# A change to a kernel

A Trainium2 kernel in raw Bass. Each change is traced through the code before it is run; then its result is given, and at the end why.

## The inputs

From the reference program:

~~~python
kernel_name = 'mk_metaformer_d1_conv_nchw256_225dac'
_drawn_inputs = setup_inputs
def setup_inputs(seed: int = 0):
    np.random.seed(seed)
    _w = jnp.asarray
    def _rec_inputs():
        import jax
        import jax.numpy as jnp
        _gk = jax.random.key(seed)
        x = -0.000125 + 0.9999 * jax.random.normal(jax.random.fold_in(_gk, 1), (32, 256, 64, 64), jnp.float32)
        return x
    x = _rec_inputs()
    def _L0_conv_setup():
        import jax, jax.numpy as jnp
        import numpy as np
        K = 2
        LAMBDA_ALPHA = 1.0
        LAMBDA_BETA = 0.5
        key = jax.random.key(seed)
        k1, k2, k3, k4, k5 = jax.random.split(key, 5)
        bs, C, H, W = (32, 256, 64, 64)
        R = 8
        hid = C // R
        x = jax.random.normal(k1, (bs, C, H, W), dtype=jnp.float32)
        w1 = jax.random.normal(k2, (hid, C), dtype=jnp.float32) * 0.05
        b1 = jnp.zeros((hid,), dtype=jnp.float32)
        w2 = jax.random.normal(k3, (K, 2 * C, hid), dtype=jnp.float32) * 0.05
        b2 = jax.random.normal(k4, (K, 2 * C), dtype=jnp.float32) * 0.05
        return {'x': x, 'w1': w1, 'b1': b1, 'w2': w2, 'b2': b2}
    _L0_conv_all = _L0_conv_setup()
    _L0_conv_in = {k: v for k, v in _L0_conv_all.items() if k in ('w1', 'b1', 'w2', 'b2', )}
    del _L0_conv_all
    def _L0_ffn_setup():
        import jax, jax.numpy as jnp
        import numpy as np
        B, S, D = (8, 4096, 256)
        H = 4 * D
        CAPACITY = 0.5
        key = jax.random.key(seed)
        ks = jax.random.split(key, 6)
        x = jax.random.normal(ks[0], (B, S, D), dtype=jnp.float32)
        attention_mask = jnp.zeros((B, 1, 1, S), dtype=jnp.float32)
        wr = jax.random.normal(ks[1], (D, 1), dtype=jnp.float32) * 0.02
        br = jnp.zeros((1,), dtype=jnp.float32)
        w1 = jax.random.normal(ks[2], (D, H), dtype=jnp.float32) * 0.02
        b1 = jnp.zeros((H,), dtype=jnp.float32)
        w2 = jax.random.normal(ks[3], (H, D), dtype=jnp.float32) * 0.02
        b2 = jnp.zeros((D,), dtype=jnp.float32)
        return {'x': x, 'attention_mask': attention_mask, 'wr': wr, 'br': br, 'w1': w1, 'b1': b1, 'w2': w2, 'b2': b2}
    _L0_ffn_all = _L0_ffn_setup()
    _L0_ffn_in = {k: v for k, v in _L0_ffn_all.items() if k in ('attention_mask', 'wr', 'br', 'w1', 'b1', 'w2', 'b2', )}
    del _L0_ffn_all
    return {
        "x": x,
        "L0_conv_w1": _L0_conv_in["w1"],
        "L0_conv_b1": _L0_conv_in["b1"],
        "L0_conv_w2": _L0_conv_in["w2"],
        "L0_conv_b2": _L0_conv_in["b2"],
        "L0_ffn_attention_mask": _L0_ffn_in["attention_mask"],
        "L0_ffn_wr": _L0_ffn_in["wr"],
        "L0_ffn_br": _L0_ffn_in["br"],
        "L0_ffn_w1": _L0_ffn_in["w1"],
        "L0_ffn_b1": _L0_ffn_in["b1"],
        "L0_ffn_w2": _L0_ffn_in["w2"],
        "L0_ffn_b2": _L0_ffn_in["b2"],
    }
def setup_inputs(seed=0):
    import zlib
    import numpy as np
    out = dict(_drawn_inputs(seed))
    spreads = {'L0_conv_b1': (0.0, 0.8), 'L0_ffn_b1': (0.0, 0.8), 'L0_ffn_b2': (0.0, 0.8)}
    factors = {'L0_conv_w1': 8.0,
     'L0_conv_w2': 8.0,
     'L0_conv_b2': 4.316,
     'L0_ffn_wr': 5.84,
     'L0_ffn_w1': 6.815,
     'L0_ffn_w2': 6.354}
    for name, (base, spread) in spreads.items():
        noise = np.random.default_rng([zlib.crc32(name.encode()), seed]).standard_normal(out[name].shape)
        drawn = base * np.exp(spread * noise) if base else spread * noise
        out[name] = jnp.asarray(drawn.astype(out[name].dtype))
    for name, factor in factors.items():
        out[name] = (out[name] * factor).astype(out[name].dtype)
    return out
~~~

## The kernel

This version passes the check below. Parts that the changes do not touch are left out, as marked.

~~~python
from contextlib import ExitStack
from concourse import mybir
from concourse.bass import IndirectOffsetOnAxis
ALU = mybir.AluOpType
ACT = mybir.ActivationFunctionType
F32 = mybir.dt.float32
F32R = mybir.dt.float32r
BF16 = mybir.dt.bfloat16
I32 = mybir.dt.int32
U32 = mybir.dt.uint32
AX_X = mybir.AxisListType.X
P = 128
DMA = 16
LAG = 3
G_RING = 2
HI_RING = 4
LO_RING = 3
AUX = 3
TURN = 3
X_RING = 4
EXTRA = 4
EPS_C = 1e-6
EPS_T = 1e-5
AT = dict(LT=-92.5, LTd=2, N1=-88, N1d=2, N1M=-72.5, NORM=-70.5, NORMd=1.5, SUM=-58, SE=-57.5,
          CV=-54, N2=-52.5, CVd=2.5, LX=-61, N2M=-33.5, TK=-31, TKd=1.4, ZS=-31.5, ZSd=1.5, RANK=-19.8,
          SC=-17.5, SCd=1.0)
def plan(chunks, fchunks, steps):
    slots = {e: [[] for _ in range(2 * steps)] for e in ("SP", "POOL", "PE", "ACT", "DVE")}
    def put(stage, k, **at):
        for engine, step in at.items():
            periods, slot = divmod(int(round(2 * step)), 2 * steps)
            slots[engine][slot].append((stage, -periods, k))
    hb = steps // fchunks
# ... lines 34 to 64 left out
    for i in range(2):
        put("N1M", i, DVE=AT["N1M"] + 0.5 * i)
    for k in range(chunks):
        t = AT["NORM"] + AT["NORMd"] * k
# ... lines 69 to 76 left out
    return slots
def bank_uses(plan_, steps, offsets):
    uses = []
    for slot in range(2 * steps):
        for job in plan_["PE"][slot]:
            if job[1] in offsets and job[0] in ("XT", "YT", "N2", "CV", "NORM", "RANK1"):
                uses += [job + (h,) for h in range(2)]
            elif job[1] in offsets and job[0] == "TK":
                uses.append(job + (0,))
    return uses
def metaformer_kernel(nc, x, x_tokens, conv_w1, conv_b1, conv_w2, conv_b2, router_w, router_b, ffn_w1, ffn_b1,
                      ffn_w2, ffn_b2, consts, out):
    IMAGES, C, TOKENS = x.shape
    H = ffn_w1.shape[1]
    HALVES = C // P
    BLOCKS = TOKENS // P
    CHUNK = 512
    CHUNKS = TOKENS // CHUNK
    SLOTS = TOKENS // 2
    CHOSEN = SLOTS - 1
    FCHUNKS = SLOTS // CHUNK
    HB = H // P
    STEPS = FCHUNKS * HB
    KGROUPS = 4
    DIGITS = 15
    ROUNDS = 8
    ROWS = IMAGES * TOKENS
    OFFSET, SCALE, WEIGHT, ROW_ID = C, C + 1, C + 2, C + 3
    ROW = C + EXTRA
    FULL = (-1, 0, 1, 2, 3)
    AHEAD = max(FULL)
    assert IMAGES > 2 * AHEAD
    PLAN = plan(CHUNKS, FCHUNKS, STEPS)
    xT = x.rearrange("b (h p) t -> b p h t", p=P)
    oT = out.rearrange("(b p j) c -> b p j c", p=P, j=BLOCKS)
    ctx = ExitStack()
    with ctx:
        def sb(name, shape, dt):
            return ctx.enter_context(nc.sbuf_tensor(name, shape, dt))
        def sem(name):
            return ctx.enter_context(nc.semaphore(name))
        X = sb("X", [P, HALVES, X_RING * CHUNK], F32)
        T = [sb(f"T{q}", [P, BLOCKS, ROW], F32) for q in range(TURN)]
# ... lines 120 to 173 left out
        base = [sb(f"base{i}", [P, 1], F32) for i in range(2)]
        above = sb("above", [P, DIGITS, BLOCKS], BF16)
        count = sb("count", [P, DIGITS], BF16)
        junk = sb("junk", [P, DIGITS], F32)
        passed = sb("passed", [P, 1], F32)
        gt_eq = sb("gt_eq", [P, 2, BLOCKS], BF16)
        incl = [sb(f"incl{i}", [P, BLOCKS], F32) for i in range(2)]
        before = [sb(f"before{i}", [P, BLOCKS], F32) for i in range(2)]
        need = sb("need", [P, 1], F32)
        chosen = incl[0]
        ones_row = sb("ones_row", [P, BLOCKS], F32)
        psum = [ctx.enter_context(nc.psum_tensor(f"psum{i}", [P, 512], F32)) for i in range(8)]
        y_ps, h_ps, aux_ps = psum[0:2], psum[2:4], psum[4:4 + AUX]
        gate_ps = psum[7]
        POOL_COL, SE_COL, LOGIT_COL, LINE_COL = 0, 16, 64, 256
        x_table = [nc.dram_tensor(f"x_table{q}", (SLOTS, ROW), F32).ap() for q in range(TURN)]
        s_const = sem("s_const")
        s_met = sem("s_met")
        s_wload = sem("s_wload")
        s_zero = sem("s_zero")
        s_zrow = sem("s_zrow")
        s_wsplit = sem("s_wsplit")
        s_rws = sem("s_rws")
        s_xt = [sem(f"s_xt{k}") for k in range(CHUNKS)]
        s_xin = [sem(f"s_xin{k}") for k in range(X_RING)]
        s_dense = [sem(f"s_dense{k}") for k in range(CHUNKS)]
        s_tok = sem("s_tok")
        s_copied = sem("s_copied")
        s_stat = [sem(f"s_stat{n}") for n in range(2)]
        s_mom = sem("s_mom")
        s_norm = sem("s_norm")
        s_part = sem("s_part")
        s_sums = sem("s_sums")
        s_pool = sem("s_pool")
        s_pooled = sem("s_pooled")
        s_hid = sem("s_hid")
        s_hidr = sem("s_hidr")
        s_hid4 = sem("s_hid4")
        s_se = sem("s_se")
        s_pre = sem("s_pre")
        s_delta = sem("s_delta")
        s_coef = sem("s_coef")
        s_cv = sem("s_cv")
        s_branch = sem("s_branch")
        s_max = sem("s_max")
        s_x2 = sem("s_x2")
        s_logit = sem("s_logit")
        s_line = sem("s_line")
        s_flat = sem("s_flat")
        s_keys = sem("s_keys")
        s_zc = sem("s_zc")
        s_zd = sem("s_zd")
        s_za = sem("s_za")
        s_cnt = sem("s_cnt")
        s_tot = sem("s_tot")
        s_before = sem("s_before")
        s_index = sem("s_index")
        s_scat = sem("s_scat")
        s_rows = [sem(f"s_rows{f}") for f in range(FCHUNKS)]
        s_un = sem("s_un")
        s_xs = sem("s_xs")
        s_xshi = sem("s_xshi")
        s_xslo = sem("s_xslo")
        s_h = sem("s_h")
        s_g = sem("s_g")
        s_ghi = sem("s_ghi")
        s_glo = sem("s_glo")
        s_mm2 = sem("s_mm2")
        s_ychan = sem("s_ychan")
        s_ytok = sem("s_ytok")
        s_y = sem("s_y")
        s_fs = [sem(f"s_fs{f}") for f in range(FCHUNKS)]
        s_chain = sem("s_chain")
        block = ctx.enter_context(nc.Block())
        TAIL = 8
        FIRST_FULL, N_FULL = 1, IMAGES - AHEAD - 1
        class Period:
            def __init__(self, b, q, offsets, before, used):
                self.b, self.q, self.offsets = b, q, offsets
                self.full = offsets == FULL
                self.uses = bank_uses(PLAN, STEPS, offsets)
                self.before = before
                self.used = used
            def image(self, off):
                return self.b + off, (self.q + off) % TURN
            def jobs(self, engine, slot):
                return [job for job in PLAN[engine][slot] if job[1] in self.offsets]
            def tail(self):
                return [(kind, off - 1, k, h) for kind, off, k, h in (self.before + self.uses)[-TAIL:]]
            def index(self, use):
                if use in self.uses:
                    return self.uses.index(use)
                return self.before.index(use) - len(self.before)
            def bank(self, job, h=0):
                return aux_ps[(self.used + self.index(job + (h,))) % AUX]
            def bank_before(self, use):
                n = len(self.before) + self.uses.index(use) - AUX
                return (self.before + self.uses)[n] if n >= 0 else None
        def run(eng, period):
            used, tail = 0, []
            for b, offsets in ((-3, (3,)), (-2, (2, 3)), (-1, (1, 2, 3)), (0, (0, 1, 2, 3))):
                p = Period(b, b % TURN, offsets, tail, used)
                period(p)
                used, tail = used + len(p.uses), p.tail()
            full = Period(None, 0, FULL, tail, used)
            assert full.tail() == tail and len(full.uses) % AUX == 0
            peeled = (N_FULL - 1) % TURN + 1
            for b in range(FIRST_FULL, FIRST_FULL + peeled):
                period(Period(b, b % TURN, FULL, tail, used))
            b0 = FIRST_FULL + peeled
            with eng.Fori(0, (N_FULL - peeled) // TURN) as i:
                for k in range(TURN):
                    b = nc.snap(i * TURN + (b0 + k), engines=[eng.engine], min_val=b0 + k,
                                max_val=FIRST_FULL + N_FULL - 1)
                    period(Period(b, (b0 + k) % TURN, FULL, tail, used))
            last = FIRST_FULL + N_FULL
            for b, offsets in ((last, (-1, 0, 1, 2)), (last + 1, (-1, 0, 1)), (last + 2, (-1, 0)), (last + 3, (-1,))):
                p = Period(b, b % TURN, offsets, tail, used)
                period(p)
                used, tail = used + len(p.uses), p.tail()
        def settled(eng):
            eng.sem_inc(s_met, 1)
        def later(b, least):
            return type(b) is not int or b >= least
        def tokens(k, n=CHUNK):
            return slice(k * n, (k + 1) * n)
        def products(b, s):
            return (HB + 1) * (FCHUNKS * b + s // HB) + s % HB + (2 if s % HB == HB - 1 else 1)
        def place(q, s, ring):
            return (q * STEPS + s) % ring
        stage_area = T[1][:].rearrange("p j c -> p (j c)")
        w1_raw = stage_area[:, 0:HALVES * H].rearrange("p (h m) -> p h m", h=HALVES)
        w2_raw = stage_area[:, HALVES * H:HALVES * H + HB * C].rearrange("p (h c) -> p h c", h=HB)
        ones_sq = stage_area[:, 6 * H:6 * H + P]
        tri_f = stage_area[:, 6 * H + P:6 * H + 2 * P]
        @block.sync
        def _(sp):
            def load_tokens(b, q, k):
                sp.dma_start(T[q][:, 4 * k:4 * k + 4, 0:C], x_tokens[b, :, 4 * k:4 * k + 4, :]).then_inc(s_xt[k], DMA)
            n = 0
            for dst, width in ((ident[:], P), (tri_f, P), (digits[:].rearrange("p k d -> p (k d)"), 4 * DIGITS),
                               (group_mask[:], KGROUPS), (spare[:], EXTRA), (out_row[:], BLOCKS), (pick[:], 4)):
                sp.dma_start(dst, consts[:, n:n + width]).then_inc(s_const, DMA)
                n += width
            for dst, src in ((cw1[:], conv_w1.rearrange("(h p) m -> p h m", p=P)), (cb1[:], conv_b1),
                             (cw2[:], conv_w2), (cb2[:], conv_b2), (rw[:], router_w), (rb[:], router_b),
                             (fb1[:], ffn_b1), (fb2[:], ffn_b2)):
                sp.dma_start(dst, src).then_inc(s_const, DMA)
            sp.dma_start(w1_raw, ffn_w1.rearrange("(h p) m -> p h m", p=P)).then_inc(s_wload, DMA)
            sp.dma_start(w2_raw, ffn_w2.rearrange("(h p) m -> p h m", p=P)).then_inc(s_wload, DMA)
            sp.wait_ge(s_zero, 2)
            sp.wait_ge(s_const, 15 * DMA)
            settled(sp)
            for q in range(TURN):
                sp.dma_start(x_table[q][SLOTS - 1:SLOTS, 0:C], un[0:1, 0, :]).then_inc(s_zrow, DMA)
                sp.dma_start(x_table[q][SLOTS - 1:SLOTS, C:ROW], spare[0:1, :]).then_inc(s_zrow, DMA)
            sp.wait_ge(s_zrow, 2 * TURN * DMA)
            def period(p):
                for slot in range(2 * STEPS):
                    for kind, off, k in p.jobs("SP", slot):
                        b, q = p.image(off)
                        if kind == "LT":
                            if later(b, TURN):
                                if k == 0:
                                    sp.wait_ge(s_scat, DMA * BLOCKS * (b - TURN + 1))
                                    settled(sp)
                                sp.wait_ge(s_dense[k], DMA * (b - TURN + 1))
                                settled(sp)
                            elif b == 1 and k == 0:
                                sp.wait_ge(s_wsplit, 2)
                                settled(sp)
                            load_tokens(b, q, k)
                        elif kind == "LX":
                            if later(b, 1) or k >= X_RING:
                                sp.wait_ge(s_logit, CHUNKS * b + k - X_RING + 1)
                                settled(sp)
                            sp.dma_start(X[:, :, tokens(k % X_RING)], xT[b, :, :, tokens(k)]
                                         ).then_inc(s_xin[k % X_RING], DMA)
                        elif kind == "DO":
                            sp.wait_ge(s_zd if k < CHUNKS // 2 else s_za, CHUNKS // 2 * b + k % (CHUNKS // 2) + 1)
                            settled(sp)
                            sp.dma_start(oT[b, :, 4 * k:4 * k + 4, :], T[q][:, 4 * k:4 * k + 4, 0:C]
                                         ).then_inc(s_dense[k], DMA)
                        elif kind == "RL":
                            if k == 0:
                                sp.wait_ge(s_scat, DMA * BLOCKS * (b + 1))
                                settled(sp)
                            if later(b, 1):
                                sp.wait_ge(s_fs[k], DMA * 4 * b)
                                settled(sp)
                            sp.dma_start(rows[k][:], x_table[q][k * CHUNK:(k + 1) * CHUNK, :]
                                         .rearrange("(p i) c -> p i c", i=4)).then_inc(s_rows[k], DMA)
            run(sp, period)
            for k in range(CHUNKS):
                sp.wait_ge(s_dense[k], DMA * IMAGES)
            for f in range(FCHUNKS):
                sp.wait_ge(s_fs[f], DMA * 4 * IMAGES)
        @block.gpsimd
        def _(pool):
            nc.gpsimd.memset(un[:], 0.0).then_inc(s_zero, 1)
            def stage(p, job):
                kind, off, k = job
                b, q = p.image(off)
                if kind == "SC":
                    if k == 0:
                        pool.wait_ge(s_index, b + 1)
                        settled(pool)
                        pool.wait_ge(s_zd, CHUNKS // 2 * (b + 1))
                        settled(pool)
                    if k >= CHUNKS // 2:
                        pool.wait_ge(s_za, CHUNKS // 2 * b + k - CHUNKS // 2 + 1)
                        settled(pool)
                    for j in range(4 * k, 4 * k + 4):
                        pool.indirect_dma_start(
                            x_table[q], IndirectOffsetOnAxis(ap=index[:, j:j + 1], axis=0), T[q][:, j, :], None,
                            bounds_check=CHOSEN - 1, oob_is_err=False).then_inc(s_scat, DMA)
                elif kind == "FS":
                    if k == 0:
                        for c in range(CHUNKS):
                            pool.wait_ge(s_dense[c], DMA * (b + 1))
                            settled(pool)
                    pool.wait_ge(s_y, 2 * (FCHUNKS * b + k + 1))
                    settled(pool)
                    for i in range(4):
                        row_id = rows[k][:, i, ROW_ID:ROW_ID + 1].bitcast(U32)
                        pool.indirect_dma_start(
                            out, IndirectOffsetOnAxis(ap=row_id, axis=0), rows[k][:, i, 0:C], None,
                            bounds_check=ROWS - 1, oob_is_err=False).then_inc(s_fs[k], DMA)
            def period(p):
                for slot in range(2 * STEPS):
                    for job in p.jobs("POOL", slot):
                        stage(p, job)
            run(pool, period)
        @block.tensor
        def _(pe):
            pe.wait_ge(s_const, DMA * 15)
            pe.wait_ge(s_wsplit, 1)
            for h in range(HALVES):
                rws = nc.tensor.matmul(aux_ps[0][:, 0:1], ones_sq, rw[:, h:h + 1],
                                       start=(h == 0), stop=(h == HALVES - 1))
            rws.then_inc(s_rws, 1)
            def flip_block(out, src, **flags):
                return nc.tensor.matmul(out, src, ident[:], is_transpose=True, skip_group_check=True, **flags)
            def bank_of(p, job, h):
                last = p.bank_before(job + (h,))
                if last is not None:
                    kind, off, k, i = last
                    b = p.b + off
                    if kind == "N2":
                        pe.wait_ge(s_copied, 2 * CHUNKS * b + 2 * k + i + 1)
                    elif kind == "CV":
                        pe.wait_ge(s_max, 2 * CHUNKS * b + 2 * k + i + 1)
                    elif kind == "NORM":
                        pe.wait_ge(s_sums, 2 * b + i + 1)
                    elif kind == "TK":
                        pe.wait_ge(s_cnt, (ROUNDS + 1) * b + k + 2)
                    elif kind == "RANK1":
                        pe.wait_ge(s_before, b + 1)
                    elif kind == "YT":
                        pe.wait_ge(s_y, 2 * FCHUNKS * b + 2 * k + i + 1)
                    else:
                        pe.wait_ge(s_xslo, 2 * FCHUNKS * b + 2 * k + i + 1)
                return p.bank(job, h)
            def flatten(b, k):
                pe.wait_ge(s_flat, CHUNKS * b + k + 1)
                col = LOGIT_COL + 4 * k
                return nc.tensor.matmul(gate_ps[:, col:col + 4], lines[:], pick[:], start=True, stop=True)
            def stage(p, job):
                kind, off, k = job
                b, q = p.image(off)
                if kind == "NORM":
                    for h in range(2):
                        bank = bank_of(p, job, h)
                        for c in range(CHUNKS // 2):
                            chunk = CHUNKS // 2 * h + c
                            pe.wait_ge(s_norm, CHUNKS * b + chunk + 1)
                            for i in range(4):
                                m = nc.tensor.matmul(bank[32 * i:32 * (i + 1), 0:C], ones_c[:],
                                                     T[q][:, 4 * chunk + i, 0:C], start=(c == 0),
                                                     stop=(c == CHUNKS // 2 - 1), tile_position=(0, 32 * i),
                                                     skip_group_check=True)
                        m.then_inc(s_part, 1)
                elif kind == "SUM":
                    pe.wait_ge(s_sums, 2 * (b + 1))
                    if later(b, 1):
                        pe.wait_ge(s_keys, b)
                    for h in range(HALVES):
                        for n in range(2):
                            m = nc.tensor.matmul(gate_ps[:, POOL_COL + h:POOL_COL + h + 1],
                                                 sums[:, n, h * P:(h + 1) * P], ones_f[:, 0:1],
                                                 start=(n == 0), stop=(n == 1))
                    m.then_inc(s_pool, 1)
                elif kind == "SE1":
                    pe.wait_ge(s_pooled, b + 1)
                    for h in range(HALVES):
                        m = nc.tensor.matmul(gate_ps[:, SE_COL:SE_COL + 1], cw1[:, h, :], pooled[:, h:h + 1],
                                             start=(h == 0), stop=(h == HALVES - 1))
                    m.then_inc(s_hid, 1)
                elif kind == "SE2":
                    pe.wait_ge(s_hid4, b + 1)
# ... lines 474 to 533 left out
            def first_product(p, s):
                h, f, bank = s % HB, s // HB, h_ps[s % 2]
                if h == 0:
                    pe.wait_ge(s_xslo, 2 * FCHUNKS * p.b + 2 * f + 2)
                if s >= 2 or -1 in p.offsets:
                    pe.wait_ge(s_g, STEPS * p.b + s - 1)
                n = 0
# ... lines 541 to 546 left out
            def second_product(b, q, s):
                h, f, hi, lo = s % HB, s // HB, g_hi[s % HI_RING], g_lo[place(q, s, LO_RING)]
                pe.wait_ge(s_glo, STEPS * b + s + 1)
                for half in range(HALVES):
                    if h == 0 and (later(b, 1) or f > 0):
                        pe.wait_ge(s_ychan, HALVES * (FCHUNKS * b + f - 1) + half + 1)
                    for n, (w, v) in enumerate(((w2_hi, hi), (w2_hi, lo), (w2_lo, hi))):
                        m = nc.tensor.matmul(y_ps[half][:], w[:, h, half * P:(half + 1) * P], v[:],
                                             start=(h == 0 and n == 0), stop=(h == HB - 1 and n == 2))
                    if half or h == HB - 1:
                        m.then_inc(s_mm2, 1)
            def period(p):
                ffn = 0 in p.offsets
                for s in range(STEPS):
                    if ffn:
                        first_product(p, s)
                    for job in p.jobs("PE", 2 * s):
                        stage(p, job)
                    if s < LAG and -1 in p.offsets:
                        second_product(*p.image(-1), STEPS + s - LAG)
                    if s >= LAG and ffn:
                        second_product(*p.image(0), s - LAG)
                    for job in p.jobs("PE", 2 * s + 1):
# ... lines 570 to 572 left out
        def _(act):
            def stage(p, job):
# ... lines 575 to 623 left out
                elif kind == "YT":
                    if later(b, 1) or k > 0:
                        act.wait_ge(s_ytok, 2 * (FCHUNKS * b + k))
                    if k < FCHUNKS - 1 or not (type(b) is int and b == IMAGES - 1):
                        act.wait_ge(s_xs, 2 * (FCHUNKS * b + k + 2))
                    for h in range(HALVES):
# ... lines 630 to 640 left out
            def period(p):
                ffn = 0 in p.offsets
                for s in range(STEPS):
                    fresh = g[place(p.q, s, G_RING)]
                    if ffn:
                        act.wait_ge(s_h, STEPS * p.b + s + 1)
                        if s >= G_RING or -1 in p.offsets:
                            act.wait_ge(s_glo, STEPS * p.b + s - G_RING + 1)
                        h = s % HB
# ... lines 650 to 658 left out
            act.wait_ge(s_const, DMA * 15)
            act.wait_ge(s_zrow, 2 * TURN * DMA)
            run(act, period)
        @block.vector
        def _(dve):
            chain = {"before": 0, "here": 0}
            def mark(ins):
                chain["here"] += 1
                ins.then_inc(s_chain, 1)
                return chain["before"] + chain["here"]
            def link(ins):
                dve.wait_ge(s_chain, mark(ins))
# ... lines 671 to 681 left out
            link(nc.vector.tensor_scalar(rw_sum[:], aux_ps[0][:, 0:1], -1.0, None, ALU.mult))
            def split_weights():
                dve.wait_ge(s_wload, 2 * DMA)
                nc.vector.tensor_copy(w1_hi[:], w1_raw)
                link(nc.vector.tensor_copy(w2_hi[:], w2_raw))
                nc.vector.tensor_tensor(w1_lo[:], w1_raw, w1_hi[:].bitcast(F32), ALU.subtract)
                link(nc.vector.tensor_tensor(w2_lo[:], w2_raw, w2_hi[:].bitcast(F32), ALU.subtract))
                dve.sem_inc(s_wsplit, 1)
            def newton(n, steps):
                a, v, u, r = norm_tmp[0][:], norm_tmp[2][:], norm_tmp[3][:], rstd[n][:]
                for _ in range(steps):
                    link(nc.vector.tensor_tensor(a, r, r, ALU.mult))
                    link(nc.vector.scalar_tensor_tensor(u, a, -0.5, v, ALU.mult, ALU.mult))
                    link(nc.vector.scalar_tensor_tensor(r, u, 1.5, r, ALU.add, ALU.mult))
            def moments(n, b, eps):
                a, d, v, u = (t[:] for t in norm_tmp)
                m, r, st = mean[n][:], rstd[n][:], stats[n]
                dve.wait_ge(s_stat[n], b + 1)
                nc.vector.tensor_tensor(d, st[:, :, 1], st[:, :, 4], ALU.subtract)
                nc.vector.tensor_tensor(a, st[:, :, 1], st[:, :, 4], ALU.add)
# ... lines 702 to 708 left out
            def digit_found(p, off, b, k):
                counts = p.bank(("TK", off, k))[:, 0:DIGITS]
                dve.wait_ge(s_tot, (ROUNDS + 1) * b + k + 1)
                link(nc.vector.tensor_scalar(junk[:], counts, float(CHOSEN), None, ALU.is_ge, ALU.add,
                                             accum_out=passed[:]))
                link(nc.vector.scalar_tensor_tensor(base[(k + 1) % 2][:], passed[:], 16.0 ** (3 - k % 4),
                                                    base[k % 2][:], ALU.mult, ALU.add))
# ... lines 716 to 734 left out
            def stage(p, job):
                kind, off, k = job
                b, q = p.image(off)
                if kind == "N1":
# ... lines 739 to 741 left out
                    if k == CHUNKS - 1:
                        ins.then_inc(s_stat[0], 1)
                elif kind == "N2":
                    for n in (2 * k, 2 * k + 1):
# ... lines 746 to 748 left out
                    if k == CHUNKS - 1:
                        ins.then_inc(s_stat[1], 1)
                elif kind == "N1M" and k == 0:
                    moments(0, b, EPS_C)
                elif kind == "N1M":
                    newton(0, 2)
                    nc.vector.scalar_tensor_tensor(offset1[:], mean[0][:], -1.0, rstd[0][:],
# ... lines 756 to 770 left out
                    nc.vector.tensor_copy(pooled[:], gate_ps[:, POOL_COL:POOL_COL + HALVES]).then_inc(s_pooled, 1)
                elif kind == "SE2":
                    dve.wait_ge(s_hidr, b + 1)
                    nc.vector.tensor_scalar(hid4[:], group_mask[:], hid[:, 0:1], None, ALU.mult).then_inc(s_hid4, 1)
                elif kind == "SE3":
                    dve.wait_ge(s_se, b + 1)
                    nc.vector.tensor_tensor(
                        pre[:],
                        gate_ps[:, SE_COL + 1:SE_COL + 1 + 2 * KGROUPS].rearrange("p (h k) -> p h k", h=HALVES),
                        cb2[:], ALU.add).then_inc(s_pre, 1)
                elif kind == "SE4":
                    dve.wait_ge(s_delta, b + 1)
                    nc.vector.tensor_scalar(coef[:, :, 0], delta[:, :, 0], 1.0, None, ALU.add)
                    nc.vector.tensor_copy(coef[:, :, 2], delta[:, :, 2])
                    link(nc.vector.tensor_scalar(coef[:, :, 1], delta[:, :, 1], 0.5, 1.0, ALU.mult, ALU.add))
                    nc.vector.scalar_tensor_tensor(coef[:, :, 3], delta[:, :, 3], 0.5, coef[:, :, 1],
                                                   ALU.mult, ALU.subtract).then_inc(s_coef, 1)
                elif kind == "CV":
                    for h in range(HALVES):
                        dve.wait_ge(s_branch, 2 * CHUNKS * b + 2 * k + h + 1)
                        nc.vector.scalar_tensor_tensor(branch[h][:], p.bank(job, h)[:], coef[:, h, 0:1],
                                                       branch[h][:], ALU.mult, ALU.max).then_inc(s_max, 1)
                    dve.wait_ge(s_xin[k % X_RING], DMA * (CHUNKS // X_RING * b + k // X_RING + 1))
                    for h in range(HALVES):
                        at = X[:, h, tokens(k % X_RING)]
                        dve.wait_ge(s_max, 2 * CHUNKS * b + 2 * k + h + 1)
                        nc.vector.scalar_tensor_tensor(at, branch[h][:], coef[:, h, 1:2], at,
                                                       ALU.add, ALU.add).then_inc(s_x2, 1)
                elif kind == "N2M" and k == 0:
                    moments(1, b, EPS_T)
                elif kind == "N2M" and k == 1:
                    newton(1, 2)
                elif kind == "N2M" and k == 2:
                    m, r, inv = mean[1][:], rstd[1][:], norm_tmp[0][:]
                    if later(b, 1):
                        dve.wait_ge(s_zd, CHUNKS // 2 * b)
                        dve.wait_ge(s_za, CHUNKS // 2 * b)
                    nc.vector.scalar_tensor_tensor(z_offset[:], m, -1.0, r, ALU.mult, ALU.mult)
                    link(nc.vector.tensor_scalar(z_scale[:], r, 1.0, None, ALU.add))
                    link(nc.vector.reciprocal(inv, z_scale[:]))
                    link(nc.vector.tensor_tensor(T[q][:, :, SCALE], r, inv, ALU.mult))
                    nc.vector.scalar_tensor_tensor(T[q][:, :, OFFSET], m, -1.0, T[q][:, :, SCALE],
                                                   ALU.mult, ALU.mult).then_inc(s_zc, 1)
                elif kind == "N2M":
                    round_keys(b, q)
                elif kind == "TK":
                    if k:
                        digit_found(p, off, b, k - 1)
                    if k == ROUNDS // 2:
                        nc.vector.tensor_scalar(tmp[1][:], digit_key[:], base[0][:, 0:1], 70000.0,
                                                ALU.is_gt, ALU.mult)
                        link(nc.vector.tensor_scalar(tmp[0][:], digit_key[:], base[0][:, 0:1], None, ALU.is_equal))
                        link(nc.vector.scalar_tensor_tensor(tmp[2][:], key_lo[:], 1.0, tmp[0][:],
                                                            ALU.add, ALU.mult))
                        nc.vector.tensor_tensor(low_key[:], tmp[2][:], tmp[1][:], ALU.add)
                        link(nc.vector.memset(base[0][:], 1.0))
                    src = digit_key if k < ROUNDS // 2 else low_key
                    link(nc.vector.scalar_tensor_tensor(
                        above[:], src[:].unsqueeze(1).to_broadcast([P, DIGITS, BLOCKS]), base[k % 2][:, 0:1],
                        digits[:, k % 4, :].unsqueeze(2).to_broadcast([P, DIGITS, BLOCKS]),
                        ALU.subtract, ALU.is_ge))
                    with nc.allow_low_precision("counts up to 32 are exact in bfloat16"):
                        nc.vector.tensor_reduce(count[:], above[:], AX_X, ALU.add).then_inc(s_cnt, 1)
                elif kind == "RANK1":
                    digit_found(p, off, b, ROUNDS - 1)
                    nc.vector.tensor_scalar(gt_eq[:, 0, :], low_key[:], base[0][:, 0:1], None, ALU.is_gt)
                    nc.vector.tensor_scalar(gt_eq[:, 1, :], low_key[:], base[0][:, 0:1], None,
                                            ALU.is_equal).then_inc(s_cnt, 1)
                elif kind == "RANK2" and k == 0:
                    dve.wait_ge(s_tot, (ROUNDS + 1) * (b + 1))
                    ranks, totals = p.bank(("RANK1", off, 0)), p.bank(("RANK1", off, 0), 1)
                    for i in range(2):
                        n = i * BLOCKS
                        ins = nc.vector.tensor_tensor_scan(incl[i][:], ones_row[:], totals[:, n:n + BLOCKS], 0.0,
                                                           ALU.mult, ALU.add)
                    link(ins)
                    nc.vector.tensor_scalar(need[:], incl[0][:, BLOCKS - 1:BLOCKS], -1.0, float(CHOSEN),
                                            ALU.mult, ALU.add)
                    for i in range(2):
                        n = i * BLOCKS
                        ins = nc.vector.tensor_tensor(tmp[i][:], incl[i][:], totals[:, n:n + BLOCKS], ALU.subtract)
                    link(ins)
                    for i in range(2):
                        n = i * BLOCKS
                        ins = nc.vector.tensor_tensor(before[i][:], tmp[i][:], ranks[:, n:n + BLOCKS], ALU.add)
                    ins.then_inc(s_before, 1)
                    dve.wait_ge(s_before, b + 1)
                elif kind == "RANK2":
                    nc.vector.scalar_tensor_tensor(tmp[0][:], before[1][:], need[:, 0:1], gt_eq[:, 1, :],
                                                   ALU.is_lt, ALU.mult)
                    link(nc.vector.scalar_tensor_tensor(tmp[1][:], before[1][:], need[:, 0:1], before[0][:],
                                                        ALU.min, ALU.add))
                    link(nc.vector.tensor_tensor(chosen[:], tmp[0][:], gt_eq[:, 0, :], ALU.add))
                    link(nc.vector.tensor_scalar(tmp[2][:], chosen[:], -float(TOKENS), float(TOKENS),
                                                 ALU.mult, ALU.add))
                    nc.vector.tensor_copy(T[q][:, :, ROW_ID].bitcast(U32), out_row[:])
                    if later(b, 1):
                        dve.wait_ge(s_scat, DMA * BLOCKS * b)
                    nc.vector.tensor_tensor(index[:], tmp[2][:], tmp[1][:], ALU.add).then_inc(s_index, 1)
                    nc.vector.tensor_scalar(out_row[:], out_row[:], float(TOKENS), None, ALU.add)
                    dve.wait_ge(s_index, b + 1)
                elif kind == "YT":
                    for i in range(2):
                        dve.wait_ge(s_ytok, 2 * (FCHUNKS * b + k) + i + 1)
                        for n in range(2):
                            row = rows[k][:, 2 * i + n, 0:C]
                            ins = nc.vector.scalar_tensor_tensor(
                                row, p.bank(job, i)[:, n * C:(n + 1) * C], rows[k][:, 2 * i + n, WEIGHT:WEIGHT + 1],
                                row, ALU.mult, ALU.add)
                        ins.then_inc(s_y, 1)
                elif kind == "XT":
                    for h in range(HALVES):
                        dve.wait_ge(s_xshi, 2 * FCHUNKS * b + 2 * k + h + 1)
                        nc.vector.tensor_tensor(xs_lo[k % 2][:, h, :], p.bank(job, h)[:],
                                                xs_hi[k % 2][:, h, :].bitcast(F32), ALU.subtract).then_inc(s_xslo, 1)
            def low_half(b, q, s):
                dve.wait_ge(s_ghi, STEPS * b + s + 1)
                if s >= LO_RING:
                    dve.wait_ge(s_mm2, products(b, s - LO_RING))
                elif later(b, 1):
                    dve.wait_ge(s_mm2, products(b - 1, STEPS + s - LO_RING))
                nc.vector.tensor_tensor(g_lo[place(q, s, LO_RING)][:], g[place(q, s, G_RING)][:],
                                        g_hi[s % HI_RING][:].bitcast(F32), ALU.subtract).then_inc(s_glo, 1)
            def period(p):
                if p.full:
                    chain.setdefault("first", chain["before"] + chain["here"])
                    chain["before"] = chain["first"] + chain.get("each", 0) * (p.b - FIRST_FULL)
                    chain["here"] = 0
                elif p.b == FIRST_FULL + N_FULL:
                    chain["before"], chain["here"] = chain["first"] + chain["each"] * N_FULL, 0
                if type(p.b) is int and p.b == -2:
                    split_weights()
                for s in range(STEPS):
                    for job in p.jobs("DVE", 2 * s):
                        stage(p, job)
                    if s == 0 and -1 in p.offsets:
                        low_half(*p.image(-1), STEPS - 1)
                    if s > 0 and 0 in p.offsets:
                        low_half(*p.image(0), s - 1)
                    for job in p.jobs("DVE", 2 * s + 1):
                        stage(p, job)
                if p.full:
                    chain["each"] = chain["here"]
            run(dve, period)
def kernel(x, L0_conv_w1, L0_conv_b1, L0_conv_w2, L0_conv_b2, L0_ffn_attention_mask, L0_ffn_wr, L0_ffn_br,
           L0_ffn_w1, L0_ffn_b1, L0_ffn_w2, L0_ffn_b2):
    import concourse.bacc as bacc
    import numpy as np
    from concourse.bass_utils import run_bass_kernel_spmd
    images, channels, height, width = x.shape
    n_tokens = height * width
    blocks = n_tokens // P
    relu_h = L0_conv_w1.shape[0]
    groups = P // relu_h
    a = {k: np.asarray(v) for k, v in (
        ("w1", L0_conv_w1), ("b1", L0_conv_b1), ("w2", L0_conv_w2), ("b2", L0_conv_b2), ("wr", L0_ffn_wr),
        ("br", L0_ffn_br), ("f1", L0_ffn_w1), ("fb1", L0_ffn_b1), ("f2", L0_ffn_w2), ("fb2", L0_ffn_b2))}
    digits = 15
    last_row = np.zeros((P, EXTRA))
    last_row[:, EXTRA - 1] = 1e9
    consts = np.concatenate([
        np.eye(P), np.triu(np.ones((P, P)), 1),
        np.tile(np.outer([4096, 256, 16, 1], np.arange(1, digits + 1)).reshape(1, -1), (P, 1)),
        np.kron(np.eye(groups), np.ones((relu_h, 1))), last_row,
        np.arange(n_tokens).reshape(P, blocks), np.kron(np.eye(4), np.eye(P // 4)[:, 0:1])], axis=1).astype(np.float32)
    xc = np.asarray(x).reshape(images, channels, n_tokens)
    arrays = {
        "x": xc,
        "x_tokens": xc.reshape(images, channels, blocks, P).transpose(0, 3, 2, 1),
        "conv_w1": np.tile(a["w1"].T, (1, groups)),
        "conv_b1": np.tile(a["b1"], groups)[:, None],
        "conv_w2": a["w2"].reshape(2, channels, 2, relu_h).transpose(0, 2, 3, 1).reshape(P, channels),
        "conv_b2": a["b2"].reshape(2, channels // P, P, 2).transpose(2, 1, 0, 3).reshape(P, -1, groups),
        "router_w": a["wr"].reshape(-1, P).T,
        "router_b": np.tile(a["br"], P)[:, None],
        "ffn_w1": a["f1"],
        "ffn_b1": a["fb1"].reshape(-1, P).T,
        "ffn_w2": a["f2"],
        "ffn_b2": a["fb2"].reshape(-1, P).T,
        "consts": consts,
    }
    arrays = {k: np.ascontiguousarray(v) for k, v in arrays.items()}
    from concourse import mybir as _mybir
    nc = bacc.Bacc("TRN2", target_bir_lowering=False, num_devices=1, dynamic_dma_scratch_size=4096)
    args = {k: nc.dram_tensor(k, v.shape, _mybir.dt.from_np(v.dtype), kind="ExternalInput").ap()
            for k, v in arrays.items()}
    out = nc.dram_tensor("out", (images * n_tokens, channels), F32, kind="ExternalOutput").ap()
    metaformer_kernel(nc, out=out, **args)
    r = run_bass_kernel_spmd(nc, [arrays], core_ids=[0])
    rows = r.results[0]["out"].reshape(images, P, blocks, channels)
    return rows.transpose(0, 3, 2, 1).reshape(images, channels, height, width)
~~~

## The check

Each version is built for the chip and then run in the instruction-level simulator with its race detector on. The run must end, and the outputs must be finite and agree with the reference within bounds. A version can fail by a data race, a semaphore race, a deadlock, NaN or inf, wrong values, a read of memory that it has not written, or a refusal by the build. The simulator fills memory that was never written with NaN and refuses most reads of bytes that still belong to an earlier tile.

## Change 1, to the kernel above

~~~diff
--- before.py
+++ after.py
@@ -301,7 +301,7 @@
             return (HB + 1) * (FCHUNKS * b + s // HB) + s % HB + (2 if s % HB == HB - 1 else 1)
         def place(q, s, ring):
             return (q * STEPS + s) % ring
-        stage_area = T[1][:].rearrange("p j c -> p (j c)")
+        stage_area = T[TURN - 1][:].rearrange("p j c -> p (j c)")
         w1_raw = stage_area[:, 0:HALVES * H].rearrange("p (h m) -> p h m", h=HALVES)
         w2_raw = stage_area[:, HALVES * H:HALVES * H + HB * C].rearrange("p (h c) -> p h c", h=HB)
         ones_sq = stage_area[:, 6 * H:6 * H + P]
@@ -339,7 +339,7 @@
                                     settled(sp)
                                 sp.wait_ge(s_dense[k], DMA * (b - TURN + 1))
                                 settled(sp)
-                            elif b == 1 and k == 0:
+                            elif b == TURN - 1 and k == 0:
                                 sp.wait_ge(s_wsplit, 2)
                                 settled(sp)
                             load_tokens(b, q, k)
@@ -898,11 +898,11 @@
                     chain["here"] = 0
                 elif p.b == FIRST_FULL + N_FULL:
                     chain["before"], chain["here"] = chain["first"] + chain["each"] * N_FULL, 0
-                if type(p.b) is int and p.b == -2:
-                    split_weights()
                 for s in range(STEPS):
                     for job in p.jobs("DVE", 2 * s):
                         stage(p, job)
+                        if job == ("N1M", AHEAD, 1) and p.offsets == (AHEAD,):
+                            split_weights()
                     if s == 0 and -1 in p.offsets:
                         low_half(*p.image(-1), STEPS - 1)
                     if s > 0 and 0 in p.offsets:
~~~

### Trace

1. The hunks in order.
   - Hunk 1: `stage_area` becomes `T[TURN - 1]`, so T[2] instead of T[1]. This moves `w1_raw`, `w2_raw`, `ones_sq` and `tri_f`.
   - Hunk 2: SP's wait `s_wsplit >= 2` moves from image 1, chunk 0 to image 2, chunk 0.
   - Hunk 3: `split_weights()` moves from the head of DVE's period -2 to just after job `("N1M", AHEAD, 1)` in the period whose offsets are `(AHEAD,)`.

2. Sizes: CHUNKS 8, FCHUNKS 4, HB 8, STEPS 32, 64 slots, TURN 3, AHEAD 3. T[2] holds 32*260 = 8320 words per partition. The staging ends at 6*1024 + 256 = 6400, so the area fits with the same shape as T[1].

3. Is the new call emitted exactly once? N1M with i=1 sits at -72, and `divmod(-144, 64)` gives (-3, 48), so the job is `("N1M", 3, 1)` in slot 48. That slot is even, and hunk 3 tests in the even loop at s=24. Offsets `(3,)` occur only for b=-3. The call runs once, at that place.

4. Does the move upset `s_chain`? `mark` counts in emission order, and the call lies before the first full period, where `chain["first"]` is fixed. The values remain consecutive. Waiting for `s_wload` there cannot block for ever: both loads are issued by SP before any of its waits.

5. Are the split weights ready for their users? DVE reaches the XT work and its `s_xslo` increments after the call, and `first_product` waits on `s_xslo`. The earlier call only moves the writes forward.

6. Is T[2] still being read when image 2 overwrites it? LT at -92.5 + 2k gives offset 3, slots 7, 11, ..., 35. Image 2 is loaded in period -1. There b=2 is below TURN, so the `elif` applies and chunk 0 waits for `s_wsplit` 2, which follows the linked `w2_lo`. Later chunks follow on SP. DVE issues the call in period -3, so there is no cycle; this closes T[2].

7. Image 1 now writes T[1], which no printed line stages into. The bytes are free. What else did the old wait order, though? SP's load of chunk k of every image ends with `.then_inc(s_xt[k], DMA)`. Image 0 and image 1 share `s_xt[0]`.

8. In the old order, split_weights stood after all of DVE's period -3. N1 lies at -88 + 2k if spaced by N1d; its last is -74, slot 44 of that period. DVE would by then have passed image 0's token waits, so `s_wsplit` 2 told SP that image 0's chunks had landed and been awaited. Only then did image 1's loads add to the same semaphores.

9. In the new order, period -3 on SP issues image 0's eight loads with no wait: b=0 meets neither branch. Period -2 reaches LT of image 1, chunk 0 at slot 7. `later(1, 3)` is false and `1 == 2` is false, so there is no wait. LX starts at -61, slot 6 of the same period, and its first four loads also do not wait. The last waits SP is shown to pass are `s_zero`, `s_const` and `s_zrow`, none of which concerns image 0's tokens.

10. So both T[0] chunk 0 and T[1] chunk 0 can be in flight with +16 each on `s_xt[0]`. The wait for image 0 would be at 16; its line lies in the omitted part of `stage`, though N1 must await the tokens. That 16 can be filled by, say, 12 increments from image 0 and 4 from image 1. The Trainium skill's DMA page says exactly this: two in-flight DMAs sharing a semaphore can satisfy the earlier threshold before the earlier data has all landed, and issue on one queue does not order completion.

11. Does another line close it? For image 2, the moved wait does not cover image 1, but LX for k >= 4 in between waits on `s_logit`, reached after DVE's earlier work. For images from 3 on, LX waits on `s_logit` come in between too, and the `s_scat` and `s_dense` waits stand. For image 1, chunk 0, only an omitted spacing in `plan` that put all LX jobs into slot 6 could interpose a wait; LX needs logits spread over about 2.5 steps, so that is unlikely.

12. Weighing: the staging move, the single call and the weight ordering hold. The lost ordering between image 0's wait and image 1's increments on `s_xt[0]` is met at the start of the warm-up. The reads of T[0] could also go stale, but the ambiguous wait comes first. The forecast is a semaphore race, with some doubt because the N1 wait itself is not printed.

Verdict before the run: it fails with a semaphore race (chance of passing: 14 in 100).

### Result

The version failed with a semaphore race.

~~~text
SemaphoreRace: SP (I-88) increments semaphore 107:s_xt0 from 16 to 32 and is not ordered after DVE (I-14203)'s wait for it >= 16, which can be met by SP (I-79) (incremented it to 16) and also by this update: on hardware the wait may pass after either.
~~~

## Trying a fix

Steps 7 to 10 found it: SP's I-88 is image 1's chunk 0 load raising `s_xt0` from 16 to 32, I-79 image 0's, I-14203 DVE's wait. Image 1's loads need an order after DVE's token waits; `s_stat[0] >= 1` supplies it without awaiting the weights.

~~~diff
--- before.py
+++ after.py
@@ -340,4 +340,7 @@
                                 sp.wait_ge(s_dense[k], DMA * (b - TURN + 1))
                                 settled(sp)
+                            elif b == 1 and k == 0:
+                                sp.wait_ge(s_stat[0], 1)
+                                settled(sp)
                             elif b == TURN - 1 and k == 0:
                                 sp.wait_ge(s_wsplit, 2)
~~~

DVE raises `s_stat[0]` after its last N1 chunk, so all eight waits of image 0 likely precede image 1's loads. Image 0's loads come earlier on SP, so no cycle forms. The next increment of `s_stat[0]` follows the counted one, which `moments` awaits. Image 2's loads keep their `s_logit` ordering. The remaining risk is the unprinted N1 code or a second order that the old `s_wsplit` wait supplied; it looks small. Chance of passing: 88 in 100.

The patched version passed the check.

The pass confirms that `s_stat[0] >= 1` restores the missing order, a cure; the patched version was not run on a chip. Image 1's first load now waits for image 0's last N1 chunk, which gives up the overlap of those loads with image 0's N1. An order after the increments that DVE's waits count, that is after image 0's completed loads, would also have removed the race. The new staging area, the single call and image 2's later wait stay. That image 2's loads "keep their `s_logit` ordering" rests on left-out spacing in `plan`.

## Why change 1 failed

The rule is on the Trainium skill's DMA page, as step 10 says: two DMAs in flight that share a semaphore can fill the earlier threshold before the earlier data has landed. A chip could thus read stale tokens (not run).

Before the change, `elif b == 1 and k == 0:` made SP wait for the weight split, and `split_weights()` stood behind all of DVE's period -3, image 0's N1 jobs included. That wait protected the staging area and, unstated, the token semaphores as well.

The trace in hindsight. Steps 7 to 10 decided it, and they hold. The spacing of N1 in step 8, the DVE token wait in steps 8 and 10 and the spacing of LX in step 11 rested on left-out lines. The message settles the doubt over the N1 wait: DVE does wait for the semaphore, and nothing orders SP's next increment after it. The trace named no second fault, and the patched version's pass agrees with the moved staging area and the single call.

To carry over. When a wait before a DMA is moved to a later image because its buffer moved, check which shared completion semaphores the following loads raise, and whether that wait was also what ordered them after the previous image's wait or after the increments that wait counts.
